# A change to a kernel

A Trainium2 kernel in raw Bass. Each change is traced through the code before it is run; then its result is given, and at the end why.

## The inputs

From the reference program:

~~~python
kernel_name = 'mk_vit_tower_d1_tok_img1024_r4_1e751f'
~~~

The reference program's inputs, by name, type and shape:

~~~text
x: float32 [2, 1, 1024, 256]
L0_tok_W1: float32 [256, 128]
L0_tok_b1: float32 [128]
L0_tok_W2: float32 [128, 1]
L0_tok_b2: float32 [1]
L0_attn_W_kv: float32 [256, 64]
L0_attn_g_kv: float32 [64]
L0_attn_W_kdec: float32 [64, 256]
L0_attn_W_vdec: float32 [64, 256]
L0_attn_W_q: float32 [256, 128]
L0_attn_W_qdec: float32 [128, 256]
L0_attn_W_krope: float32 [256, 512]
L0_attn_W_qrope: float32 [128, 512]
L0_attn_W_o: float32 [256, 256]
L0_ffn_gate_weight: float32 [8, 256]
L0_ffn_gate_up_proj: float32 [8, 512, 256]
L0_ffn_down_proj: float32 [8, 256, 256]
L0_ffn_similarity_matrix: float32 [8, 8]
~~~

## The kernel

This version passes the check below. Parts that the changes do not touch are left out, as marked.

~~~python
from contextlib import ExitStack
import concourse.bass as bass
from concourse import mybir
F32 = mybir.dt.float32
F32R = mybir.dt.float32r
BF16 = mybir.dt.bfloat16
ALU = mybir.AluOpType
ACT = mybir.ActivationFunctionType
AX = mybir.AxisListType
P = 128
B, T, D = 2, 1024, 256
TT = B * T // P
BT = T // P
DC = D // P
HEADS, CON, ROPE = 16, 16, 32
HD = CON + ROPE
J = 4
G = HEADS // J
KVR, QR = 64, 128
E, F = 8, 256
FC = F // P
TOKH = 128
W = 512
FULL = 256
NW = B * T // W
BIG = float(2 ** 100)
LOWEST = -3.0e38
class Chain:
    def __init__(self, eng, sem, base=0):
        self.eng, self.sem, self.base, self.n = eng, sem, base, 0
    def did(self, ins):
        self.n += 1
        ins.then_inc(self.sem, 1)
        return ins
    def settle(self):
        self.eng.wait_ge(self.sem, self.base + self.n)
def head_start(eng, *sems):
    for s in sems:
        eng.sem_inc(s, 1)
def three(pe, out, stat, mov, first=True, last=True):
    (sh, sl), (mh, ml) = stat, mov
    pe.matmul(out, sh, mh, start=first, stop=False)
    pe.matmul(out, sh, ml, start=False, stop=False)
    return pe.matmul(out, sl, mh, start=False, stop=last)
def prepare(nc, d, k):
    with ExitStack() as ctx:
        def sb(name, shape, dt=F32):
            return ctx.enter_context(nc.sbuf_tensor(name, shape, dt))
        def sem(name):
            return ctx.enter_context(nc.semaphore(name))
# ... lines 51 to 59 left out
        ex = sb("ex", [P, TT])
        rs = sb("rs", [P, TT])
        wt = sb("wt", [P, TT])
        stats = sb("stats", [P, TT, 6])
        mv = sb("mv", [P, TT, 2])
        ve = sb("ve", [P, TT])
        sd = sb("sd", [P, TT])
        rstd = sb("rstd", [P, TT])
        xn = xin
# ... lines 69 to 82 left out
        ps = [ctx.enter_context(nc.psum_tensor(f"pa{i}", [P, W], F32)) for i in range(8)]
# ... lines 84 to 87 left out
        diff_ready, exp_ready, var_ready, sd_ready = (sem(n) for n in ("diff_ready", "exp_ready", "var_ready", "sd_ready"))
        xn_ready, turned, xn_turned = (sem(n) for n in ("xn_ready", "turned", "xn_turned"))
# ... lines 90 to 93 left out
        dve_step, pool_step, mask_in = sem("dve_step"), sem("pool_step"), sem("mask_in")
        with nc.Block() as block:
            @block.sync
            def _(sp):
                for c in range(DC):
                    sp.dma_start(xT[:, c, :], d["xT"][c * P:(c + 1) * P, :]).then_inc(xT_in, 16)
                sp.dma_start(w1[:], d["W1"].rearrange("(c p) h -> p c h", p=P)).then_inc(tok_w_in, 16)
                sp.dma_start(b1[:], d["b1"].rearrange("(p a) -> p a", a=1)).then_inc(tok_w_in, 16)
                sp.dma_start(w2[:], d["W2"]).then_inc(tok_w_in, 16)
                sp.dma_start(b2[:], d["b2"].rearrange("(p a) -> p a", a=1).to_broadcast([P, 1])).then_inc(tok_w_in, 16)
                sp.dma_start(xin[:], d["x"].rearrange("(t p) e -> p t e", p=P)).then_inc(x_in, 16)
                sp.dma_start(wq[:], d["W_q"].rearrange("(c p) r -> p c r", p=P)).then_inc(low_w_in, 16)
                sp.dma_start(wkv[:], d["W_kv"].rearrange("(c p) r -> p c r", p=P)).then_inc(low_w_in, 16)
                sp.dma_start(gkv[:], d["g_kv"].rearrange("(a r) -> a r", a=1).to_broadcast([P, KVR])).then_inc(low_w_in, 16)
                sp.dma_start(wkr[:], d["W_krope"].rearrange("(c p) n -> p c n", p=P)).then_inc(dec_w_in, 16)
                sp.dma_start(wqx[:, :, 0:J * ROPE], d["W_qrope"].rearrange("p (g n) -> p g n", g=G)).then_inc(dec_w_in, 16)
                sp.dma_start(wqx[:, :, J * ROPE:J * HD], d["W_qdec"].rearrange("p (g n) -> p g n", g=G)).then_inc(dec_w_in, 16)
                for r in range(2):
                    rows = slice(r * KVR, (r + 1) * KVR)
                    sp.dma_start(wkx[rows, :, 0:J * CON], d["W_kdec"].rearrange("p (g n) -> p g n", g=G)).then_inc(dec_w_in, 16)
                    sp.dma_start(wkx[rows, :, J * CON:], d["W_vdec"].rearrange("p (g n) -> p g n", g=G)).then_inc(dec_w_in, 16)
                sp.dma_start(k["cos"][:], d["cos"].rearrange("(t p) r -> p t r", p=P)).then_inc(tab_in, 16)
                sp.dma_start(k["sin"][:], d["sin"].rearrange("(t p) r -> p t r", p=P)).then_inc(tab_in, 16)
                sp.wait_ge(tab_in, 32)
# ... lines 118 to 277 left out
def kvtmp(k, n):
    return k["kv"][:, n * W:(n + 1) * W]
def chunks():
    for t in range(BT):
        for ck in range(t // 4 + 1):
            yield t, ck, min(W, (t + 1) * P - ck * W)
def steps():
    for c in range(BT // 4):
        for kt in range(4 * c + 4):
            yield c, kt, max(0, kt - 4 * c) * P
CH = list(chunks())
ST = list(steps())
NC, NS = len(CH), len(ST)
RAWS = 4
TILES = ((0, 3), (3, 6), (6, 8), (8, 8))
VALUES = ((0, 3), (3, 5), (5, 9), (9, 12))
NV = len(VALUES)
def slot(tiles):
    first, after = tiles
# ... lines 297 to 313 left out
def attention(nc, k):
    with ExitStack() as ctx:
        def sb(name, shape, dt=F32):
            return ctx.enter_context(nc.sbuf_tensor(name, shape, dt))
        def sem(name):
            return ctx.enter_context(nc.semaphore(name))
        Q0, K0 = 2 * J * ROPE, 2 * J * ROPE + J * CON
        V0 = 2 * J * ROPE + 2 * J * CON
        SCALE = float(1.0 / (float(HD) ** 0.5))
# ... lines 323 to 329 left out
        mx = sb("mx", [P, 2, BT])
# ... lines 331 to 334 left out
        xn, qc, kv, vst, att = (k[n] for n in ("xn", "qc", "kv", "vst", "att"))
        ident, ident_b, mask_qk, mask_kq = (k[n] for n in ("ident", "ident_b", "mask_qk", "mask_kq"))
        prep = [ctx.enter_context(nc.psum_tensor(f"prep{i}", [P, W], F32)) for i in range(2)]
        mxp = [ctx.enter_context(nc.psum_tensor(f"mxp{i}", [P, W], F32)) for i in range(2)]
        sc = [ctx.enter_context(nc.psum_tensor(f"sc{i}", [P, W], F32)) for i in range(2)]
        acc = ctx.enter_context(nc.psum_tensor("acc", [P, W], F32))
        otr = ctx.enter_context(nc.psum_tensor("otr", [P, W], F32))
# ... lines 342 to 347 left out
        def next_half(g, b):
            return (g, 1) if b == 0 else (g + 1, 0)
# ... lines 350 to 376 left out
        with nc.Block() as block:
# ... lines 378 to 393 left out
                def turn(hd, j, b, hh, projected):
                    pe.wait_ge(raw_ready, projected)
                    pe.wait_ge(kst_ready, 1 + hd * 2 + hh)
                    for i in range(4):
                        last = pe.transpose(prep[0][0:2 * HD, i * P:(i + 1) * P],
                                            khl[:, b, 4 * hh + i, j].rearrange("p a r -> p (a r)").bitcast(F32), ident[:])
                    last.then_inc(k_turned, 1)
                    pe.wait_ge(qb_ready, 1 + hd * 2 + hh)
                    for i in range(4):
                        last = pe.transpose(prep[1][0:2 * HD, i * P:(i + 1) * P],
                                            qd[:, b, 4 * hh + i, j].rearrange("p a r -> p (a r)"), ident[:])
                    last.then_inc(q_turned, 1)
# ... lines 406 to 504 left out
            def _(act):
# ... lines 506 to 520 left out
                def operands(hd, r, hh):
# ... lines 522 to 526 left out
                    act.wait_ge(q_turned, 1 + hd * 2 + (hh + 1))
                    act.activation(qa[0:2 * HD, r, cols], prep[1][0:2 * HD, :], ACT.Copy).then_inc(qa_ready, 1)
                def max_rows(hd, r):
                    act.wait_ge(m_turned, hd * 2 + 1)
                    act.activation(qa[2 * HD:2 * HD + 2, r, 0:W], mxp[0][0:2, :], ACT.Copy).then_inc(mrow_ready, 1)
                def exponential(hd, u):
                    lo = ST[u][2]
# ... lines 534 to 536 left out
                    elif u >= 2:
                        act.wait_ge(av_done, 1 + hd * NV)
                    act.activation(prob[:, u, lo:W], sc[u % 2][:, lo:W], ACT.Exp, scale=SCALE).then_inc(exp_done, 1)
                def group(g, last):
                    for hd, half, j, b, events in slots(g, last):
# ... lines 542 to 564 left out
            def _(pool):
                with pool.Fori(0, G - 1) as g:
                    arrange(pool, pool_step, g * 2, g * 2 + 1, 1)
                    arrange(pool, pool_step, g * 2 + 1, g * 2 + 2, 0)
                arrange(pool, pool_step, 2 * G - 2, 2 * G - 1, 1)
            @block.vector
            def _(dve):
                def low_queries(hd, r, hh):
                    cols = slice(hh * W, (hh + 1) * W)
                    dve.wait_ge(qa_ready, hd * 2 + (hh + 1))
                    dve.tensor_tensor(qb[0:2 * HD, r, cols], prep[1][0:2 * HD, :],
                                      qa[0:2 * HD, r, cols].bitcast(F32), ALU.subtract).then_inc(qb_ready, 1)
                def maximum(hd, x):
                    t, ck, w = CH[x]
                    dve.wait_ge(max_ps, hd * NC + (x + 1))
                    dve.tensor_reduce(k["pmax"][:, ck, t:t + 1], mxp[x % 2][:, 0:w], AX.X, ALU.max).then_inc(max_taken, 1)
                def maxima(hd, r):
                    dve.wait_ge(max_taken, 1 + hd * NC + NC)
                    dve.tensor_tensor(mx[:, r], k["pmax"][:, 0, :], k["pmax"][:, 1, :], ALU.max).then_inc(dve_step, 1)
                    dve.wait_ge(dve_step, hd * 2 + 1)
                    dve.tensor_scalar(mcol[:, r, :, 0], mx[:, r], -1.0, None, ALU.mult).then_inc(dve_step, 1)
                    dve.wait_ge(dve_step, hd * 2 + 2)
                    dve.scalar_tensor_tensor(out=mcol[:, r, :, 1], in0=mx[:, r], scalar=-1.0,
                                             in1=mcol[:, r, :, 0].bitcast(F32), op0=ALU.mult, op1=ALU.subtract).then_inc(mcol_ready, 1)
                def max_rows(hd, r):
                    dve.wait_ge(m_turned, hd * 2 + 2)
                    dve.tensor_copy(qa[2 * HD:2 * HD + 2, r, W:2 * W], mxp[1][0:2, :]).then_inc(mrow2_ready, 1)
                def take_output(hd):
                    dve.wait_ge(av_done, 1 + hd * NV + NV)
                    dve.wait_ge(o_turned, 1 + hd)
                    dve.tensor_copy(osb[:], acc[:, 0:2 * P]).then_inc(o_taken, 1)
                def divide(hd, g, j, b):
                    dve.wait_ge(o_turned, 1 + hd + 1)
                    o = otr[:, 0:BT * 32].rearrange("p (t r) -> p t r", t=BT)
                    dve.wait_ge(att_ready, 1 + hd)
                    dve.reciprocal(rcp[:], o[:, :, CON]).then_inc(o_step, 1)
                    dve.wait_ge(o_step, hd + 1)
                    dst = att[:, b * BT:(b + 1) * BT, bass.ds((g * J + j) * CON, CON)]
                    dve.tensor_tensor(dst, o[:, :, 0:CON],
                                      rcp[:].rearrange("p (t a) -> p t a", a=1).to_broadcast([P, BT, CON]),
                                      ALU.mult).then_inc(att_ready, 1)
                def group(g, last):
                    for hd, half, j, b, events in slots(g, last):
# ... lines 608 to 630 left out
def experts(nc, d, k):
    with ExitStack() as ctx:
        def sb(name, shape, dt=F32):
            return ctx.enter_context(nc.sbuf_tensor(name, shape, dt))
        def sem(name):
            return ctx.enter_context(nc.semaphore(name))
        att, h, ident = k["att"], k["h"], k["ident"]
        wo = sb("wo", [P, DC, D])
        attT = sb("attT", [P, DC, B * T])
        stats = sb("stats2", [P, TT, 6])
        mv = sb("mv2", [P, TT, 2])
        ve = sb("ve2", [P, TT])
        sd = sb("sd2", [P, TT])
        rstd = sb("rstd2", [P, TT])
        xn = att
        yT = attT
        yh = sb("yh", [P, DC, B * T], F32R)
        yl = sb("yl", [P, DC, B * T], F32R)
        gw = sb("gw", [P, DC, E])
        gu = sb("gu", [P, 2, DC, 2 * F])
        dn = sb("dn", [P, 2, FC, D])
        guh = sb("guh", [P, 2, DC, 2 * F], F32R)
        gul = sb("gul", [P, 2, DC, 2 * F], F32R)
        dnh = sb("dnh", [P, 2, FC, D], F32R)
        dnl = sb("dnl", [P, 2, FC, D], F32R)
        sg = sb("sg", [P, 2, FC, W])
        hm = sb("hm", [P, 2, FC, W])
        hmh = sb("hmh", [P, 2, FC, W], F32R)
        hml = sb("hml", [P, 2, FC, W], F32R)
        R = {n: sb("r_" + n, [P, TT, E]) for n in ("lg", "ex", "p", "eq", "cd", "f1", "f2", "p2", "wd", "cb")}
        S = {n: sb("s_" + n, [P, TT]) for n in ("mx", "sum", "r", "m1", "m2", "c", "w1", "w2", "t")}
        rank = sb("rank", [P, E])
        M = {n: sb("m_" + n, [P, E, E]) for n in ("sim", "ms", "eq", "cd", "map", "id", "t")}
        V = {n: sb("v_" + n, [P, E]) for n in ("pres", "prim", "neg", "bs", "c", "go", "stay")}
        prod = sb("prod", [P, TT, E, E])
        ones = sb("ones", [P, P])
        iot = sb("iot", [P, E])
        ps = [ctx.enter_context(nc.psum_tensor(f"pc{i}", [P, W], F32)) for i in range(8)]
        (wo_in, gw_in, at_turned, at_ready, o_ps, h_ready, var_ready, sd_ready, xn_ready, y_turned, y_full, y_hi, y_lo,
         lg_ps, lg_max, ex_ready, pres_ready, pres_ps, cb_ready, w_split, gu_ps, sg_ready, hm_ready,
         hmh_ready, hml_ready, w_hi, dn_ps, acc_done, dve_step, pool_step, out_done, const2) = (sem(n) for n in (
             "wo_in", "gw_in", "at_turned", "at_ready", "o_ps", "h_ready", "var2_ready", "sd2_ready", "xn2_ready",
             "y_turned", "y_full", "y_hi", "y_lo", "lg_ps", "lg_max", "ex2_ready", "pres_ready", "pres_ps", "cb_ready",
             "w_split", "gu_ps", "sg_ready", "hm_ready", "hmh_ready", "hml_ready", "w_hi", "dn_ps",
             "acc_done", "dve2_step", "pool2_step", "out_done", "const2"))
        ex_in = [sem(f"ex_in{u}") for u in range(2)]
        with nc.Block() as block:
            @block.sync
            def _(sp):
                sp.dma_start(wo[:], d["W_o"].rearrange("(c p) n -> p c n", p=P)).then_inc(wo_in, 16)
                sp.dma_start(gw[:], d["gateT"].rearrange("(c p) e -> p c e", p=P)).then_inc(gw_in, 16)
                sp.dma_start(M["sim"][:].rearrange("p a b -> p (a b)"),
                             d["sim"].rearrange("a b -> (a b)").rearrange("(o n) -> o n", o=1).to_broadcast([P, E * E])).then_inc(gw_in, 16)
                with sp.Fori(0, E // 2) as e2:
                    for u in range(2):
                        e = e2 * 2 + u
                        sp.wait_ge(w_split, 1 + e2 * 2)
                        sp.dma_start(gu[:, u], d["guT"][bass.ds(e, 1)].rearrange("o (c p) f -> p (o c) f", p=P)).then_inc(ex_in[u], 16)
                        sp.dma_start(dn[:, u], d["dnT"][bass.ds(e, 1)].rearrange("o (c p) f -> p (o c) f", p=P)).then_inc(ex_in[u], 16)
                sp.wait_ge(acc_done, 1 + E * NW)
                sp.dma_start(d["out"].rearrange("(t p) e -> p t e", p=P), h[:]).then_inc(out_done, 16)
                sp.wait_ge(out_done, 16)
            @block.gpsimd
            def _(pool):
                pool.iota(iot[:], pattern=[[-1, E]], base=E, channel_multiplier=0,
                          allow_small_or_imprecise_dtypes=True).then_inc(pool_step, 1)
                pool.memset(M["id"][:], 0.0).then_inc(pool_step, 1)
                pool.wait_ge(pool_step, 2)
                pool.affine_select(out=M["id"][:], in_=M["id"][:], compare_op=ALU.not_equal, fill=1.0,
                                   base=0, pattern=[[1, E], [-1, E]], channel_multiplier=0).then_inc(const2, 1)
                pool.memset(ones[:], 1.0).then_inc(const2, 1)
                head_start(pool, w_split)
                with pool.Fori(0, E // 2) as e2:
                    for u in range(2):
                        e = e2 * 2 + u
                        pool.wait_ge(w_hi, e + 1)
                        pool.tensor_tensor(gul[:, u], gu[:, u], guh[:, u].bitcast(F32), ALU.subtract)
                        pool.tensor_tensor(dnl[:, u], dn[:, u], dnh[:, u].bitcast(F32), ALU.subtract).then_inc(w_split, 1)
            @block.tensor
            def _(pe):
                for n in range(NW):
                    for c in range(DC):
                        m = n * DC + c
                        if m >= 4:
                            pe.wait_ge(at_ready, m - 3)
                        for i in range(4):
                            last = pe.transpose(ps[m % 4][:, i * P:(i + 1) * P], att[:, 4 * n + i, c * P:(c + 1) * P], ident[:])
                        last.then_inc(at_turned, 1)
                pe.wait_ge(wo_in, 16)
                for t in range(TT):
                    pe.wait_ge(at_ready, (t // 4) * DC + 2)
                    if t >= 4:
                        pe.wait_ge(h_ready, t - 3)
                    for c in range(DC):
                        last = pe.matmul(ps[4 + t % 4][:, 0:D], attT[:, c, t * P:(t + 1) * P], wo[:, c, :], start=(c == 0), stop=(c == DC - 1))
                    last.then_inc(o_ps, 1)
                for n in range(NW):
                    pe.wait_ge(xn_ready, 4 * n + 4)
                    for c in range(DC):
                        m = n * DC + c
                        if m >= 4:
                            pe.wait_ge(y_lo, m - 3)
                        for i in range(4):
                            last = pe.transpose(ps[m % 4][:, i * P:(i + 1) * P], xn[:, 4 * n + i, c * P:(c + 1) * P], ident[:])
                        last.then_inc(y_turned, 1)
                pe.wait_ge(gw_in, 32)
                pe.wait_ge(y_full, NW * DC)
                for t in range(TT):
                    for c in range(DC):
                        last = pe.matmul(ps[4][:, t * E:(t + 1) * E], yT[:, c, t * P:(t + 1) * P], gw[:, c, :], start=(c == 0), stop=(c == DC - 1))
                last.then_inc(lg_ps, 1)
                pe.wait_ge(pres_ready, 1)
                pe.wait_ge(const2, 2)
                pe.matmul(ps[5][:, 0:E], ones[:], V["pres"][:], start=True, stop=True).then_inc(pres_ps, 1)
                pe.wait_ge(cb_ready, 1)
                pe.wait_ge(y_lo, NW * DC)
                def up(e, u, n):
                    it = e * NW + n
                    cols = slice(n * W, (n + 1) * W)
                    if n == 0:
                        pe.wait_ge(w_split, 1 + e + 1)
                    pe.wait_ge(hm_ready, 1 + it * FC)
                    for fc in range(FC):
                        for s in range(2):
                            f = slice(s * F + fc * P, s * F + (fc + 1) * P)
                            for c in range(DC):
                                last = three(pe, ps[2 * fc + s][:], (guh[:, u, c, f], gul[:, u, c, f]),
                                             (yh[:, c, cols], yl[:, c, cols]), c == 0, c == DC - 1)
                        last.then_inc(gu_ps, 1)
                def down(e, u, n):
                    it = e * NW + n
                    r = n % 2
                    pe.wait_ge(hml_ready, it * FC + FC)
                    pe.wait_ge(acc_done, 1 + it)
                    for i in range(4):
                        tok = slice(i * P, (i + 1) * P)
                        for fc in range(FC):
                            last = three(pe, ps[4 + i][:, 0:D], (hmh[:, r, fc, tok], hml[:, r, fc, tok]),
                                         (dnh[:, u, fc, :], dnl[:, u, fc, :]), fc == 0, fc == FC - 1)
                        last.then_inc(dn_ps, 1)
                def pair(e2, first):
                    for u in range(2):
                        for n in range(NW):
                            e = e2 * 2 + u
                            up(e, u, n)
                            if n:
                                down(e, u, n - 1)
                            elif not (first and u == 0):
                                down(e - 1, 1 - u, NW - 1)
                pair(0, True)
                with pe.Fori(1, E // 2) as e2:
                    pair(e2, False)
                down(E - 1, 1, NW - 1)
            @block.scalar
            def _(act):
                def high_weights(e2, u, first):
                    act.wait_ge(ex_in[u], e2 * 32 + 32)
                    if not first:
                        act.wait_ge(dn_ps, e2 * (8 * NW) + (u - 1) * (4 * NW))
                        act.wait_ge(w_split, 1 + e2 * 2 + (u - 1))
                    act.activation(guh[:, u], gu[:, u], ACT.Copy)
                    act.activation(dnh[:, u], dn[:, u], ACT.Copy).then_inc(w_hi, 1)
                for n in range(NW):
                    for c in range(DC):
                        m = n * DC + c
                        act.wait_ge(at_turned, m + 1)
                        act.activation(attT[:, c, n * W:(n + 1) * W], ps[m % 4][:], ACT.Copy).then_inc(at_ready, 1)
                act.wait_ge(var_ready, 1)
                act.activation(sd[:], ve[:], ACT.Sqrt).then_inc(sd_ready, 1)
                act.wait_ge(o_ps, TT)
                for n in range(NW):
                    for c in range(DC):
                        m = n * DC + c
                        cols = slice(n * W, (n + 1) * W)
                        act.wait_ge(y_turned, m + 1)
                        act.activation(yT[:, c, cols], ps[m % 4][:], ACT.Copy).then_inc(y_full, 1)
                        act.activation(yh[:, c, cols], ps[m % 4][:], ACT.Copy).then_inc(y_hi, 1)
                act.wait_ge(lg_max, 1)
                act.activation(R["ex"][:], R["lg"][:], ACT.Exp).then_inc(ex_ready, 1)
                def pair(e2, first, more):
                    for u in range(2):
                        for n in range(NW):
                            it = e2 * (2 * NW) + (u * NW + n)
                            r = n % 2
                            for fc in range(FC):
                                act.wait_ge(gu_ps, it * FC + (fc + 1))
                                act.activation(sg[:, r, fc, :], ps[2 * fc][:], ACT.Silu).then_inc(sg_ready, 1)
                            for fc in range(FC):
                                act.wait_ge(hm_ready, 1 + it * FC + (fc + 1))
                                act.activation(hmh[:, r, fc, :], hm[:, r, fc, :], ACT.Copy).then_inc(hmh_ready, 1)
                            if n == 2 and u == 0:
                                high_weights(e2, 1, first)
                            if n == 2 and u == 1 and more:
                                high_weights(e2 + 1, 0, False)
                high_weights(0, 0, True)
                pair(0, True, True)
                with act.Fori(1, E // 2 - 1) as e2:
                    pair(e2, False, True)
                pair(E // 2 - 1, False, False)
            @block.vector
            def _(dve):
                step = Chain(dve, dve_step)
                def did(ins):
                    step.did(ins)
                    step.settle()
                for t in range(TT):
                    dve.wait_ge(o_ps, t + 1)
                    dve.tensor_tensor(h[:, t, :], h[:, t, :], ps[4 + t % 4][:, 0:D], ALU.add).then_inc(h_ready, 1)
                dve.wait_ge(h_ready, TT)
                for t in range(TT):
                    step.did(dve.bn_stats(stats[:, t, :], h[:, t, :]))
                step.settle()
                for t in range(TT):
                    step.did(dve.bn_aggr(mv[:, t, :], stats[:, t, :]))
                step.settle()
                dve.tensor_scalar(ve[:], mv[:, :, 1], 1e-5, None, ALU.add).then_inc(var_ready, 1)
                dve.wait_ge(sd_ready, 1)
                did(dve.reciprocal(rstd[:], sd[:]))
                dve.wait_ge(at_turned, NW * DC)
                for t in range(TT):
                    dve.tensor_scalar(xn[:, t, :], h[:, t, :], mv[:, t, 0:1], rstd[:, t:t + 1],
                                      ALU.subtract, ALU.mult).then_inc(xn_ready, 1)
                for n in range(NW):
                    for c in range(DC):
                        m = n * DC + c
                        cols = slice(n * W, (n + 1) * W)
                        dve.wait_ge(y_hi, m + 1)
                        dve.tensor_tensor(yl[:, c, cols], ps[m % 4][:], yh[:, c, cols].bitcast(F32), ALU.subtract).then_inc(y_lo, 1)
                def wide(s):
                    return S[s][:].rearrange("p (t a) -> p t a", a=1).to_broadcast([P, TT, E])
                def each(v):
                    return v[:].rearrange("p (a e) -> p a e", a=1).to_broadcast([P, TT, E])
                dve.wait_ge(lg_ps, 1)
                lg = ps[4][:, 0:TT * E].rearrange("p (t e) -> p t e", e=E)
                did(dve.tensor_reduce(S["mx"][:], lg, AX.X, ALU.max))
                dve.tensor_tensor(R["lg"][:], lg, wide("mx"), ALU.subtract).then_inc(lg_max, 1)
                dve.wait_ge(ex_ready, 1)
                did(dve.tensor_reduce(S["sum"][:], R["ex"][:], AX.X, ALU.add))
                did(dve.reciprocal(S["r"][:], S["sum"][:]))
                did(dve.tensor_tensor(R["p"][:], R["ex"][:], wide("r"), ALU.mult))
                dve.wait_ge(const2, 2)
                def largest(src, m, f):
                    did(dve.tensor_reduce(S[m][:], R[src][:], AX.X, ALU.max))
                    did(dve.tensor_tensor(R["eq"][:], R[src][:], wide(m), ALU.is_equal))
                    did(dve.tensor_tensor(R["cd"][:], R["eq"][:], each(iot), ALU.mult))
                    did(dve.tensor_reduce(S["c"][:], R["cd"][:], AX.X, ALU.max))
                    did(dve.tensor_tensor(R[f][:], each(iot), wide("c"), ALU.is_equal))
                largest("p", "m1", "f1")
                did(dve.scalar_tensor_tensor(out=R["p2"][:], in0=R["f1"][:], scalar=-2.0, in1=R["p"][:], op0=ALU.mult, op1=ALU.add))
                dve.tensor_reduce(V["pres"][:], R["f1"][:].rearrange("p t e -> p e t"), AX.X, ALU.add).then_inc(pres_ready, 1)
                largest("p2", "m2", "f2")
                did(dve.tensor_tensor(S["t"][:], S["m1"][:], S["m2"][:], ALU.add))
                did(dve.tensor_scalar(S["t"][:], S["t"][:], 1e-12, None, ALU.max))
                did(dve.reciprocal(S["r"][:], S["t"][:]))
# ... lines 885 to 889 left out
                def over_i(v):
                    return v[:].rearrange("p (a e) -> p a e", a=1).to_broadcast([P, E, E])
                def over_j(v):
                    return v[:].rearrange("p (e a) -> p e a", a=1).to_broadcast([P, E, E])
                dve.wait_ge(pres_ps, 1)
                dve.wait_ge(gw_in, 32)
                did(dve.tensor_scalar(V["prim"][:], ps[5][:, 0:E], 0.5, None, ALU.is_ge))
                did(dve.tensor_scalar(V["neg"][:], V["prim"][:], -LOWEST, LOWEST, ALU.mult, ALU.add))
                did(dve.tensor_tensor(M["ms"][:], M["sim"][:], over_i(V["prim"]), ALU.mult))
                did(dve.tensor_tensor(M["ms"][:], M["ms"][:], over_i(V["neg"]), ALU.add))
# ... lines 900 to 912 left out
                step.settle()
                dve.tensor_reduce(R["cb"][:], prod[:], AX.X, ALU.add).then_inc(cb_ready, 1)
                dve.wait_ge(cb_ready, 1)
                head_start(dve, hm_ready, acc_done)
                def gated(it, r):
                    for fc in range(FC):
                        dve.wait_ge(sg_ready, it * FC + (fc + 1))
                        dve.tensor_tensor(hm[:, r, fc, :], sg[:, r, fc, :], ps[2 * fc + 1][:], ALU.mult).then_inc(hm_ready, 1)
                    for fc in range(FC):
                        dve.wait_ge(hmh_ready, it * FC + (fc + 1))
                        dve.tensor_tensor(hml[:, r, fc, :], hm[:, r, fc, :], hmh[:, r, fc, :].bitcast(F32), ALU.subtract).then_inc(hml_ready, 1)
                def add_down(it, e, n):
                    for i in range(4):
                        t = 4 * n + i
                        dve.wait_ge(dn_ps, it * 4 + (i + 1))
                        last = dve.scalar_tensor_tensor(out=h[:, t, :], in0=ps[4 + i][:, 0:D],
                                                        scalar=R["cb"][:, t, bass.ds(e, 1)], in1=h[:, t, :],
                                                        op0=ALU.mult, op1=ALU.add)
                    last.then_inc(acc_done, 1)
                def pair(e2, first):
                    for u in range(2):
                        for n in range(NW):
                            it = e2 * (2 * NW) + (u * NW + n)
                            gated(it, n % 2)
                            if n:
                                add_down(it - 1, e2 * 2 + u, n - 1)
                            elif not (first and u == 0):
                                add_down(it - 1, e2 * 2 + (u - 1), NW - 1)
                pair(0, True)
                with dve.Fori(1, E // 2) as e2:
                    pair(e2, False)
                add_down(E * NW - 1, E - 1, NW - 1)
def tower(nc, d):
    with ExitStack() as ctx:
        def sb(name, shape, dt=F32):
            return ctx.enter_context(nc.sbuf_tensor(name, shape, dt))
# ... lines 949 to 951 left out
            "ident": sb("ident", [P, P]), "ident_b": sb("ident_b", [P, P], BF16),
# ... lines 953 to 955 left out
        with ExitStack() as inner:
            def sbi(name, shape, dt=F32):
                return inner.enter_context(nc.sbuf_tensor(name, shape, dt))
# ... lines 959 to 973 left out
_WEIGHTS = ['L0_tok_W1', 'L0_tok_b1', 'L0_tok_W2', 'L0_tok_b2', 'L0_attn_W_kv', 'L0_attn_g_kv', 'L0_attn_W_kdec',
            'L0_attn_W_vdec', 'L0_attn_W_q', 'L0_attn_W_qdec', 'L0_attn_W_krope', 'L0_attn_W_qrope', 'L0_attn_W_o']
def kernel(**inputs):
# ... lines 977 to 994 left out
    d = {n: nc.dram_tensor("in_" + n, a.shape, mybir.dt.from_np(a.dtype), kind="ExternalInput").ap()
         for n, a in arrays.items()}
    d["out"] = nc.dram_tensor("out_h", (B * T, D), F32, kind="ExternalOutput").ap()
# ... lines 998 to 1001 left out
~~~

## The check

Each version is built for the chip and then run in the instruction-level simulator with its race detector on. The run must end, and the outputs must be finite and agree with the reference within bounds. A version can fail by a data race, a semaphore race, a deadlock, NaN or inf, wrong values, a read of memory that it has not written, or a refusal by the build. The simulator fills memory that was never written with NaN and refuses most reads of bytes that still belong to an earlier tile.

## Change 1, to the kernel above

~~~diff
--- before.py
+++ after.py
@@ -646,7 +646,8 @@
         yT = attT
         yh = sb("yh", [P, DC, B * T], F32R)
         yl = sb("yl", [P, DC, B * T], F32R)
-        gw = sb("gw", [P, DC, E])
+        gw = sb("gw", [P, DC, 32])
+        lgs = sb("lgs", [P, W])
         gu = sb("gu", [P, 2, DC, 2 * F])
         dn = sb("dn", [P, 2, FC, D])
         guh = sb("guh", [P, 2, DC, 2 * F], F32R)
@@ -666,19 +667,23 @@
         ones = sb("ones", [P, P])
         iot = sb("iot", [P, E])
         ps = [ctx.enter_context(nc.psum_tensor(f"pc{i}", [P, W], F32)) for i in range(8)]
+        def quarter(i):
+            return ps[4 + i // 2][:, (i % 2) * D:(i % 2 + 1) * D]
         (wo_in, gw_in, at_turned, at_ready, o_ps, h_ready, var_ready, sd_ready, xn_ready, y_turned, y_full, y_hi, y_lo,
          lg_ps, lg_max, ex_ready, pres_ready, pres_ps, cb_ready, w_split, gu_ps, sg_ready, hm_ready,
-         hmh_ready, hml_ready, w_hi, dn_ps, acc_done, dve_step, pool_step, out_done, const2) = (sem(n) for n in (
+         hmh_ready, hml_ready, w_hi, dn_ps, acc_done, dve_step, pool_step, out_done, const2, gw_zero, gw_ready, lg_raw, lg_taken) = (sem(n) for n in (
              "wo_in", "gw_in", "at_turned", "at_ready", "o_ps", "h_ready", "var2_ready", "sd2_ready", "xn2_ready",
              "y_turned", "y_full", "y_hi", "y_lo", "lg_ps", "lg_max", "ex2_ready", "pres_ready", "pres_ps", "cb_ready",
              "w_split", "gu_ps", "sg_ready", "hm_ready", "hmh_ready", "hml_ready", "w_hi", "dn_ps",
-             "acc_done", "dve2_step", "pool2_step", "out_done", "const2"))
+             "acc_done", "dve2_step", "pool2_step", "out_done", "const2",
+             "gw_zero", "gw_ready", "lg_raw", "lg_taken"))
         ex_in = [sem(f"ex_in{u}") for u in range(2)]
         with nc.Block() as block:
             @block.sync
             def _(sp):
                 sp.dma_start(wo[:], d["W_o"].rearrange("(c p) n -> p c n", p=P)).then_inc(wo_in, 16)
-                sp.dma_start(gw[:], d["gateT"].rearrange("(c p) e -> p c e", p=P)).then_inc(gw_in, 16)
+                sp.wait_ge(gw_zero, 1)
+                sp.dma_start(gw[:, :, 0:E], d["gateT"].rearrange("(c p) e -> p c e", p=P)).then_inc(gw_ready, 16)
                 sp.dma_start(M["sim"][:].rearrange("p a b -> p (a b)"),
                              d["sim"].rearrange("a b -> (a b)").rearrange("(o n) -> o n", o=1).to_broadcast([P, E * E])).then_inc(gw_in, 16)
                 with sp.Fori(0, E // 2) as e2:
@@ -692,6 +697,7 @@
                 sp.wait_ge(out_done, 16)
             @block.gpsimd
             def _(pool):
+                pool.memset(gw[:], 0.0).then_inc(gw_zero, 1)
                 pool.iota(iot[:], pattern=[[-1, E]], base=E, channel_multiplier=0,
                           allow_small_or_imprecise_dtypes=True).then_inc(pool_step, 1)
                 pool.memset(M["id"][:], 0.0).then_inc(pool_step, 1)
@@ -700,12 +706,20 @@
                                    base=0, pattern=[[1, E], [-1, E]], channel_multiplier=0).then_inc(const2, 1)
                 pool.memset(ones[:], 1.0).then_inc(const2, 1)
                 head_start(pool, w_split)
-                with pool.Fori(0, E // 2) as e2:
+                def low_weights(e, u):
+                    pool.wait_ge(w_hi, e + 1)
+                    pool.tensor_tensor(gul[:, u], gu[:, u], guh[:, u].bitcast(F32), ALU.subtract)
+                    pool.tensor_tensor(dnl[:, u], dn[:, u], dnh[:, u].bitcast(F32), ALU.subtract).then_inc(w_split, 1)
+                low_weights(0, 0)
+                for n in range(NW):
+                    for c in range(DC):
+                        cols = slice(n * W, (n + 1) * W)
+                        pool.wait_ge(y_hi, n * DC + (c + 1))
+                        pool.tensor_tensor(yl[:, c, cols], yT[:, c, cols], yh[:, c, cols].bitcast(F32), ALU.subtract).then_inc(y_lo, 1)
+                low_weights(1, 1)
+                with pool.Fori(1, E // 2) as e2:
                     for u in range(2):
-                        e = e2 * 2 + u
-                        pool.wait_ge(w_hi, e + 1)
-                        pool.tensor_tensor(gul[:, u], gu[:, u], guh[:, u].bitcast(F32), ALU.subtract)
-                        pool.tensor_tensor(dnl[:, u], dn[:, u], dnh[:, u].bitcast(F32), ALU.subtract).then_inc(w_split, 1)
+                        low_weights(e2 * 2 + u, u)
             @block.tensor
             def _(pe):
                 for n in range(NW):
@@ -717,38 +731,47 @@
                             last = pe.transpose(ps[m % 4][:, i * P:(i + 1) * P], att[:, 4 * n + i, c * P:(c + 1) * P], ident[:])
                         last.then_inc(at_turned, 1)
                 pe.wait_ge(wo_in, 16)
-                for t in range(TT):
-                    pe.wait_ge(at_ready, (t // 4) * DC + 2)
-                    if t >= 4:
-                        pe.wait_ge(h_ready, t - 3)
-                    for c in range(DC):
-                        last = pe.matmul(ps[4 + t % 4][:, 0:D], attT[:, c, t * P:(t + 1) * P], wo[:, c, :], start=(c == 0), stop=(c == DC - 1))
-                    last.then_inc(o_ps, 1)
-                for n in range(NW):
+                def residual(n):
+                    for t in range(4 * n, 4 * n + 4):
+                        pe.wait_ge(at_ready, n * DC + 2)
+                        if t >= 4:
+                            pe.wait_ge(h_ready, t - 3)
+                        for c in range(DC):
+                            last = pe.matmul(quarter(t % 4), attT[:, c, t * P:(t + 1) * P], wo[:, c, :], start=(c == 0), stop=(c == DC - 1))
+                        last.then_inc(o_ps, 1)
+                def turn(n):
                     pe.wait_ge(xn_ready, 4 * n + 4)
                     for c in range(DC):
                         m = n * DC + c
-                        if m >= 4:
-                            pe.wait_ge(y_lo, m - 3)
+                        if m >= 2:
+                            pe.wait_ge(y_hi, m - 1)
                         for i in range(4):
-                            last = pe.transpose(ps[m % 4][:, i * P:(i + 1) * P], xn[:, 4 * n + i, c * P:(c + 1) * P], ident[:])
+                            last = pe.transpose(ps[6 + m % 2][:, i * P:(i + 1) * P], xn[:, 4 * n + i, c * P:(c + 1) * P], ident[:])
                         last.then_inc(y_turned, 1)
-                pe.wait_ge(gw_in, 32)
-                pe.wait_ge(y_full, NW * DC)
-                for t in range(TT):
+                def logits():
+                    pe.wait_ge(gw_ready, 16)
+                    pe.wait_ge(y_hi, NW * DC)
                     for c in range(DC):
-                        last = pe.matmul(ps[4][:, t * E:(t + 1) * E], yT[:, c, t * P:(t + 1) * P], gw[:, c, :], start=(c == 0), stop=(c == DC - 1))
-                last.then_inc(lg_ps, 1)
-                pe.wait_ge(pres_ready, 1)
-                pe.wait_ge(const2, 2)
-                pe.matmul(ps[5][:, 0:E], ones[:], V["pres"][:], start=True, stop=True).then_inc(pres_ps, 1)
-                pe.wait_ge(cb_ready, 1)
-                pe.wait_ge(y_lo, NW * DC)
+                        for n in range(NW):
+                            last = pe.matmul(ps[6][32 * n:32 * n + 32, :], gw[:, c, :], yT[:, c, n * W:(n + 1) * W],
+                                             start=(c == 0), stop=(c == DC - 1))
+                    last.then_inc(lg_raw, 1)
+                def turn_logits():
+                    pe.wait_ge(lg_taken, 1)
+                    for i in range(4):
+                        last = pe.transpose(ps[7][:, i * P:(i + 1) * P], lgs[:, i * P:(i + 1) * P], ident[:])
+                    last.then_inc(lg_ps, 1)
+                def presence():
+                    pe.wait_ge(pres_ready, 1)
+                    pe.wait_ge(const2, 2)
+                    pe.matmul(ps[6][:, 0:E], ones[:], V["pres"][:], start=True, stop=True).then_inc(pres_ps, 1)
                 def up(e, u, n):
                     it = e * NW + n
                     cols = slice(n * W, (n + 1) * W)
                     if n == 0:
                         pe.wait_ge(w_split, 1 + e + 1)
+                    if isinstance(e, int) and e == 0:
+                        pe.wait_ge(y_lo, DC * (n + 1))
                     pe.wait_ge(hm_ready, 1 + it * FC)
                     for fc in range(FC):
                         for s in range(2):
@@ -765,7 +788,7 @@
                     for i in range(4):
                         tok = slice(i * P, (i + 1) * P)
                         for fc in range(FC):
-                            last = three(pe, ps[4 + i][:, 0:D], (hmh[:, r, fc, tok], hml[:, r, fc, tok]),
+                            last = three(pe, quarter(i), (hmh[:, r, fc, tok], hml[:, r, fc, tok]),
                                          (dnh[:, u, fc, :], dnl[:, u, fc, :]), fc == 0, fc == FC - 1)
                         last.then_inc(dn_ps, 1)
                 def pair(e2, first):
@@ -773,10 +796,23 @@
                         for n in range(NW):
                             e = e2 * 2 + u
                             up(e, u, n)
+                            if first and u == 0 and n == 0:
+                                turn(2)
+                                turn(3)
+                                logits()
+                            elif first and u == 0 and n == 1:
+                                turn_logits()
+                            elif first and u == 0 and n == 2:
+                                presence()
                             if n:
                                 down(e, u, n - 1)
                             elif not (first and u == 0):
                                 down(e - 1, 1 - u, NW - 1)
+                for n in range(3):
+                    residual(n)
+                turn(0)
+                residual(3)
+                turn(1)
                 pair(0, True)
                 with pe.Fori(1, E // 2) as e2:
                     pair(e2, False)
@@ -795,34 +831,51 @@
                         m = n * DC + c
                         act.wait_ge(at_turned, m + 1)
                         act.activation(attT[:, c, n * W:(n + 1) * W], ps[m % 4][:], ACT.Copy).then_inc(at_ready, 1)
-                act.wait_ge(var_ready, 1)
-                act.activation(sd[:], ve[:], ACT.Sqrt).then_inc(sd_ready, 1)
-                act.wait_ge(o_ps, TT)
-                for n in range(NW):
+                def deviation(n):
+                    act.wait_ge(var_ready, n + 1)
+                    act.activation(sd[:, 4 * n:4 * n + 4], ve[:, 4 * n:4 * n + 4], ACT.Sqrt).then_inc(sd_ready, 1)
+                def high_tokens(n):
+                    act.wait_ge(o_ps, 4 * n + 4)
                     for c in range(DC):
                         m = n * DC + c
                         cols = slice(n * W, (n + 1) * W)
                         act.wait_ge(y_turned, m + 1)
-                        act.activation(yT[:, c, cols], ps[m % 4][:], ACT.Copy).then_inc(y_full, 1)
-                        act.activation(yh[:, c, cols], ps[m % 4][:], ACT.Copy).then_inc(y_hi, 1)
-                act.wait_ge(lg_max, 1)
-                act.activation(R["ex"][:], R["lg"][:], ACT.Exp).then_inc(ex_ready, 1)
+                        act.activation(yT[:, c, cols], ps[6 + m % 2][:], ACT.Copy)
+                        act.activation(yh[:, c, cols], ps[6 + m % 2][:], ACT.Copy).then_inc(y_hi, 1)
+                def silus(it, r):
+                    for fc in range(FC):
+                        act.wait_ge(gu_ps, it * FC + (fc + 1))
+                        act.activation(sg[:, r, fc, :], ps[2 * fc][:], ACT.Silu).then_inc(sg_ready, 1)
+                def high_hidden(it, r):
+                    for fc in range(FC):
+                        act.wait_ge(hm_ready, 1 + it * FC + (fc + 1))
+                        act.activation(hmh[:, r, fc, :], hm[:, r, fc, :], ACT.Copy).then_inc(hmh_ready, 1)
                 def pair(e2, first, more):
                     for u in range(2):
                         for n in range(NW):
                             it = e2 * (2 * NW) + (u * NW + n)
-                            r = n % 2
-                            for fc in range(FC):
-                                act.wait_ge(gu_ps, it * FC + (fc + 1))
-                                act.activation(sg[:, r, fc, :], ps[2 * fc][:], ACT.Silu).then_inc(sg_ready, 1)
-                            for fc in range(FC):
-                                act.wait_ge(hm_ready, 1 + it * FC + (fc + 1))
-                                act.activation(hmh[:, r, fc, :], hm[:, r, fc, :], ACT.Copy).then_inc(hmh_ready, 1)
+                            silus(it, n % 2)
+                            if first and u == 0 and n == 1:
+                                act.wait_ge(lg_max, 1)
+                                act.activation(R["ex"][:], R["lg"][:], ACT.Exp).then_inc(ex_ready, 1)
+                            if first and u == 0 and n == 0:
+                                high_tokens(2)
+                                high_tokens(3)
+                            high_hidden(it, n % 2)
+                            if first and u == 0 and n == 0:
+                                act.wait_ge(lg_raw, 1)
+                                act.activation(lgs[:], ps[6][:], ACT.Copy).then_inc(lg_taken, 1)
                             if n == 2 and u == 0:
                                 high_weights(e2, 1, first)
                             if n == 2 and u == 1 and more:
                                 high_weights(e2 + 1, 0, False)
                 high_weights(0, 0, True)
+                deviation(0)
+                deviation(1)
+                high_tokens(0)
+                deviation(2)
+                high_tokens(1)
+                deviation(3)
                 pair(0, True, True)
                 with act.Fori(1, E // 2 - 1) as e2:
                     pair(e2, False, True)
@@ -833,37 +886,58 @@
                 def did(ins):
                     step.did(ins)
                     step.settle()
-                for t in range(TT):
-                    dve.wait_ge(o_ps, t + 1)
-                    dve.tensor_tensor(h[:, t, :], h[:, t, :], ps[4 + t % 4][:, 0:D], ALU.add).then_inc(h_ready, 1)
-                dve.wait_ge(h_ready, TT)
-                for t in range(TT):
-                    step.did(dve.bn_stats(stats[:, t, :], h[:, t, :]))
-                step.settle()
-                for t in range(TT):
-                    step.did(dve.bn_aggr(mv[:, t, :], stats[:, t, :]))
-                step.settle()
-                dve.tensor_scalar(ve[:], mv[:, :, 1], 1e-5, None, ALU.add).then_inc(var_ready, 1)
-                dve.wait_ge(sd_ready, 1)
-                did(dve.reciprocal(rstd[:], sd[:]))
-                dve.wait_ge(at_turned, NW * DC)
-                for t in range(TT):
-                    dve.tensor_scalar(xn[:, t, :], h[:, t, :], mv[:, t, 0:1], rstd[:, t:t + 1],
-                                      ALU.subtract, ALU.mult).then_inc(xn_ready, 1)
-                for n in range(NW):
-                    for c in range(DC):
-                        m = n * DC + c
-                        cols = slice(n * W, (n + 1) * W)
-                        dve.wait_ge(y_hi, m + 1)
-                        dve.tensor_tensor(yl[:, c, cols], ps[m % 4][:], yh[:, c, cols].bitcast(F32), ALU.subtract).then_inc(y_lo, 1)
+                def add_attention(n):
+                    for t in range(4 * n, 4 * n + 4):
+                        dve.wait_ge(o_ps, t + 1)
+                        dve.tensor_tensor(h[:, t, :], h[:, t, :], quarter(t % 4), ALU.add).then_inc(h_ready, 1)
+                add_attention(0)
+                for n in range(NW):
+                    tiles = range(4 * n, 4 * n + 4)
+                    dve.wait_ge(h_ready, 4 * n + 4)
+                    for t in tiles:
+                        step.did(dve.bn_stats(stats[:, t, :], h[:, t, :]))
+                    step.settle()
+                    for t in tiles:
+                        step.did(dve.bn_aggr(mv[:, t, :], stats[:, t, :]))
+                    step.settle()
+                    dve.tensor_scalar(ve[:, 4 * n:4 * n + 4], mv[:, 4 * n:4 * n + 4, 1], 1e-5, None, ALU.add).then_inc(var_ready, 1)
+                    if n + 1 < NW:
+                        add_attention(n + 1)
+                    dve.wait_ge(sd_ready, n + 1)
+                    did(dve.reciprocal(rstd[:, 4 * n:4 * n + 4], sd[:, 4 * n:4 * n + 4]))
+                    if n == 0:
+                        dve.wait_ge(at_turned, NW * DC)
+                    for t in tiles:
+                        dve.tensor_scalar(xn[:, t, :], h[:, t, :], mv[:, t, 0:1], rstd[:, t:t + 1],
+                                          ALU.subtract, ALU.mult).then_inc(xn_ready, 1)
+                def gated(it, r):
+                    for fc in range(FC):
+                        dve.wait_ge(sg_ready, it * FC + (fc + 1))
+                        dve.tensor_tensor(hm[:, r, fc, :], sg[:, r, fc, :], ps[2 * fc + 1][:], ALU.mult).then_inc(hm_ready, 1)
+                    for fc in range(FC):
+                        dve.wait_ge(hmh_ready, it * FC + (fc + 1))
+                        dve.tensor_tensor(hml[:, r, fc, :], hm[:, r, fc, :], hmh[:, r, fc, :].bitcast(F32), ALU.subtract).then_inc(hml_ready, 1)
+                def add_down(it, e, n):
+                    for i in range(4):
+                        t = 4 * n + i
+                        dve.wait_ge(dn_ps, it * 4 + (i + 1))
+                        last = dve.scalar_tensor_tensor(out=h[:, t, :], in0=quarter(i),
+                                                        scalar=R["cb"][:, t, bass.ds(e, 1)], in1=h[:, t, :],
+                                                        op0=ALU.mult, op1=ALU.add)
+                    last.then_inc(acc_done, 1)
+                head_start(dve, hm_ready, acc_done)
+                gated(0, 0)
                 def wide(s):
                     return S[s][:].rearrange("p (t a) -> p t a", a=1).to_broadcast([P, TT, E])
                 def each(v):
                     return v[:].rearrange("p (a e) -> p a e", a=1).to_broadcast([P, TT, E])
                 dve.wait_ge(lg_ps, 1)
-                lg = ps[4][:, 0:TT * E].rearrange("p (t e) -> p t e", e=E)
-                did(dve.tensor_reduce(S["mx"][:], lg, AX.X, ALU.max))
-                dve.tensor_tensor(R["lg"][:], lg, wide("mx"), ALU.subtract).then_inc(lg_max, 1)
+                lg = ps[7][:].rearrange("p (i n e) -> p n i e", n=NW, e=32)[:, :, :, 0:E]
+                def by_bank(v):
+                    return v.rearrange("p (n i) e -> p n i e", n=NW)
+                did(dve.tensor_copy(by_bank(R["p2"][:]), lg))
+                did(dve.tensor_reduce(S["mx"][:], R["p2"][:], AX.X, ALU.max))
+                dve.tensor_tensor(R["lg"][:], R["p2"][:], wide("mx"), ALU.subtract).then_inc(lg_max, 1)
                 dve.wait_ge(ex_ready, 1)
                 did(dve.tensor_reduce(S["sum"][:], R["ex"][:], AX.X, ALU.add))
                 did(dve.reciprocal(S["r"][:], S["sum"][:]))
@@ -878,6 +952,9 @@
                 largest("p", "m1", "f1")
                 did(dve.scalar_tensor_tensor(out=R["p2"][:], in0=R["f1"][:], scalar=-2.0, in1=R["p"][:], op0=ALU.mult, op1=ALU.add))
                 dve.tensor_reduce(V["pres"][:], R["f1"][:].rearrange("p t e -> p e t"), AX.X, ALU.add).then_inc(pres_ready, 1)
+                gated(1, 1)
+                dve.wait_ge(dn_ps, 4)
+                gated(2, 0)
                 largest("p2", "m2", "f2")
                 did(dve.tensor_tensor(S["t"][:], S["m1"][:], S["m2"][:], ALU.add))
                 did(dve.tensor_scalar(S["t"][:], S["t"][:], 1e-12, None, ALU.max))
@@ -892,8 +969,8 @@
                 def over_j(v):
                     return v[:].rearrange("p (e a) -> p e a", a=1).to_broadcast([P, E, E])
                 dve.wait_ge(pres_ps, 1)
-                dve.wait_ge(gw_in, 32)
-                did(dve.tensor_scalar(V["prim"][:], ps[5][:, 0:E], 0.5, None, ALU.is_ge))
+                dve.wait_ge(gw_in, 16)
+                did(dve.tensor_scalar(V["prim"][:], ps[6][:, 0:E], 0.5, None, ALU.is_ge))
                 did(dve.tensor_scalar(V["neg"][:], V["prim"][:], -LOWEST, LOWEST, ALU.mult, ALU.add))
                 did(dve.tensor_tensor(M["ms"][:], M["sim"][:], over_i(V["prim"]), ALU.mult))
                 did(dve.tensor_tensor(M["ms"][:], M["ms"][:], over_i(V["neg"]), ALU.add))
@@ -913,30 +990,18 @@
                 step.settle()
                 dve.tensor_reduce(R["cb"][:], prod[:], AX.X, ALU.add).then_inc(cb_ready, 1)
                 dve.wait_ge(cb_ready, 1)
-                head_start(dve, hm_ready, acc_done)
-                def gated(it, r):
-                    for fc in range(FC):
-                        dve.wait_ge(sg_ready, it * FC + (fc + 1))
-                        dve.tensor_tensor(hm[:, r, fc, :], sg[:, r, fc, :], ps[2 * fc + 1][:], ALU.mult).then_inc(hm_ready, 1)
-                    for fc in range(FC):
-                        dve.wait_ge(hmh_ready, it * FC + (fc + 1))
-                        dve.tensor_tensor(hml[:, r, fc, :], hm[:, r, fc, :], hmh[:, r, fc, :].bitcast(F32), ALU.subtract).then_inc(hml_ready, 1)
-                def add_down(it, e, n):
-                    for i in range(4):
-                        t = 4 * n + i
-                        dve.wait_ge(dn_ps, it * 4 + (i + 1))
-                        last = dve.scalar_tensor_tensor(out=h[:, t, :], in0=ps[4 + i][:, 0:D],
-                                                        scalar=R["cb"][:, t, bass.ds(e, 1)], in1=h[:, t, :],
-                                                        op0=ALU.mult, op1=ALU.add)
-                    last.then_inc(acc_done, 1)
                 def pair(e2, first):
                     for u in range(2):
                         for n in range(NW):
                             it = e2 * (2 * NW) + (u * NW + n)
+                            if first and u == 0 and n < 3:
+                                if n:
+                                    add_down(n - 1, 0, n - 1)
+                                continue
                             gated(it, n % 2)
                             if n:
                                 add_down(it - 1, e2 * 2 + u, n - 1)
-                            elif not (first and u == 0):
+                            else:
                                 add_down(it - 1, e2 * 2 + (u - 1), NW - 1)
                 pair(0, True)
                 with dve.Fori(1, E // 2) as e2:
~~~

### Trace

1. Hunks in order.
- Buffers: `gw` becomes [P, DC, 32]; `lgs` [P, W] is new.
- `quarter(i)` names half a bank: i=0,1 in `ps[4]`, i=2,3 in `ps[5]`. New semaphores are `gw_zero`, `gw_ready`, `lg_raw`, `lg_taken`.
- Sync: the gate load waits for `gw_zero` and signals `gw_ready`; `gw_in` now counts only `sim`.
- Pool: memsets `gw`, computes `yl` from `yT` and `yh`, and peels experts 0 and 1.
- PE: `residual` and `down` write quarters; `turn` uses `ps[6]`/`ps[7]`; logits go to `ps[6]`, their transposes to `ps[7]`, presence to `ps[6]`; turns 2 and 3, logits and presence move into the first pair.
- ACT: square roots per four tiles, high tokens split, `Exp` moved, `lgs` copied.
- DVE: normalisation per group, `gated` 0 to 2 moved forward, logits read from `ps[7]`, residual and down sums read from quarters.

2. Gate weights. Pool zeroes all 32 columns, `gw_zero` reaches 1, then the DMA writes columns 0:8. PE waits `gw_ready` 16, which only that DMA supplies. `sim` has `gw_in` alone, and DVE waits 16. Each wait has one full source, so a partial count from another DMA cannot pass it. Both `gw` parts are written before the matmul.

3. Does the early schedule block? PE `residual(0)` needs no `h_ready`; t=4 needs 1, t=11 needs 8. DVE adds group 0, signals `var_ready` 1, then adds group 1, so `h_ready` reaches 8. ACT's `deviation(0)` gives `sd_ready` 1. DVE writes `xn` 0..3 after `at_turned` 8, PE turns 0, then `residual(3)` needs `h_ready` up to 12, supplied inside DVE n=1. DVE n=2 adds group 3 after `o_ps` 13..16. ACT passes `high_tokens(0)`, `deviation(2)`, `high_tokens(1)` (after `turn(1)`, `xn_ready` 8), `deviation(3)`. No circle here.

4. First pair. PE `up` it=0 needs `w_split` 2 (Pool after `w_hi` 1), `y_lo` 2 and `hm_ready` 1 (head start after DVE's loop). ACT does both silus, then high tokens 2 and 3. PE `turn(2)`, m=4, needs `y_hi` 3; m=7 needs 6; logits need 8. DVE `gated(0,0)` waits `hmh_ready` 2, which ACT supplies after the tokens; ACT then waits `lg_raw`, supplied by logits. PE `up` it=1 needs `hm_ready` 3 and `y_lo` 4, then `turn_logits` needs `lg_taken` 1. All are supplied.

5. Router interleave. ACT's silus for it=1 precede `Exp`; DVE supplies `lg_max`, then `pres_ready`, then `gated(1,1)` makes `hm_ready` 5. PE `down` it=0 has `hml_ready` 2 and `acc_done` 1, giving `dn_ps` 4. `up` it=2 runs, `presence` runs, and `down` it=1 waits `acc_done` 2. DVE passes `dn_ps` 4, `gated(2,0)`, `pres_ps` 1, reaches `cb_ready`, then performs `add_down(0,0,0)`, giving 2. Then `add_down(1,...)` and `gated(3,1)` follow PE order. The printed waits do not deadlock.

6. Does `gated(2,0)` overwrite slot 0 while `down(0)` reads it? `hml` is written after the DVE wait on `dn_ps` 4. ACT writes `hmh` slot 0 after `hm_ready` 6, produced after the same wait. It closes. For it=3, `add_down(1,...)` waits through `dn_ps` 8 before `gated(3,1)`.

7. Pool and weights. `yT` and `yh` are both written by ACT and only the second signals `y_hi`; ACT is a strict FIFO with the semaphore on the second instruction, the same pairing as `guh`/`dnh`. Pool waits m+1, and its operands are SBUF, legal for it. `low_weights(1,1)` needs `w_hi` 2, produced at ACT it=2, which does not need expert 1. Loop totals remain E. `yT` aliases `attT`; `high_tokens(n)` waits `o_ps` 4n+4, so those columns are no longer read.

8. Logit layout. For c=0 and c=1, PE writes `ps[6][32n:32n+32, :]`, M=32, N=512. The Trainium skill's PSUM page makes the zero region bank × quadrant, so four open groups in four quadrants are independent. All 128 partitions are written before `lgs`. Transposing block i gives column 128i+32n+e, and the view picks tile 4n+i in order. Indices agree. `ps[6]` and `ps[7]` were drained by `y_hi` 8; presence follows `lg_taken` through the chain to `pres_ready`.

9. Do quarters lose accumulation bits? In `residual`, t=0 completes c=0,1 before t=1 starts in `ps[4]`. In `down`, quarter 0 finishes six matmuls before quarter 1 starts. A start clears bits, not data, so finished values remain. No wrong sum arises from this alone.

10. Are both halves of a bank used by two engines at once? In `residual`, t=0 writes `ps[4][:, 0:256]` and does `then_inc(o_ps, 1)`. PE immediately issues t=1 to `quarter(1)`, `ps[4][:, 256:512]`; its waits are `at_ready` 2, already met, and none on `h_ready` because `if t >= 4` is false. DVE waits `o_ps` 1 and reads `quarter(0)`. Nothing orders this DVE read with the t=1 write: same bank, all four quadrants, different columns.

11. Do later trips restore the order? t=4 waits `h_ready` 1, the read of t=0, then writes `ps[4][:, 0:256]` while DVE may be reading t=1 from columns 256:512; that read is counted only by `h_ready` 2. t=15 waits 12 and writes `ps[5]` while the t=14 read is released. `down` repeats it: i=0 raises `dn_ps`, PE goes on to i=1 in `ps[4]`, and `add_down` reads quarter 0. `acc_done` guards only the next four quarters. Before the change each i or t%4 had its own bank, `ps[4+i]`, so the same waits sufficed.

12. Does disjointness of columns excuse it? The Trainium skill's PSUM page says a TensorE write and a VectorE access to one bank × quadrant collide even at disjoint columns, and that protection must go by bank, not address. The question stays open in no place: both accesses cover 128 partitions.

13. Space: `gw` grows 192 bytes and `lgs` adds 2048 per partition; the total cannot be formed from the printed lines.

14. Forecast: no deadlock, stale read or wrong index was found. The first fault met is the unordered PE write and DVE read in bank `ps[4]` at t=0/t=1, repeated in every `down`. The printed waits permit it from the first group, so a PSUM bank conflict is expected. The remaining doubt is how strictly the detector treats disjoint columns.

Verdict before the run: it fails with a data race (chance of passing: 27 in 100).

### Result

The version failed with a data race.

~~~text
PsumBankConflict: PSUM bank conflict (core 0): DVE READ(pc4) and the earlier PE WRITE(pc4) both use PSUM bank 4, partitions 0-31, and nothing orders them: the earlier instruction is PE instruction #4436 and engine DVE is only synchronized with PE instructions through #4434.
Prior Instruction I-18684 :  PE Matmult out=[dt.float32@pc4_set+256:[[512, 128], [1, 256]]] in=[dt.float32@wo_set+256:[[512, 128], [1, 256]], dt.float32@attT_set+2176:[[4096, 128], [1, 128]]] start_tensor_calc=False stop_tensor_calc=True tile_size=(128, 128) tile_position=(0, 0)  update:S[o_ps]++1
Current Instruction I-20422 : DVE TensorTensor wait:S[o_ps]>=1 out=[dt.float32@h_set:[[4096, 128], [1, 256]]] in=[dt.float32@h_set:[[4096, 128], [1, 256]], dt.float32@pc4_set:[[512, 128], [1, 256]]] op=AluOpType.add  update:S[h_ready]++1
~~~

## Trying a fix

Steps 10 and 11 found it: `pc4_set+256` in PE #4436 is the t=1 write, while DVE reads t=0 at `o_ps>=1`, synchronized only through #4434. Both bank halves need completion before either read, and both reads before a rewrite; `down` has the same slip.

~~~diff
--- before.py
+++ after.py
@@ -736,5 +736,5 @@
                         pe.wait_ge(at_ready, n * DC + 2)
                         if t >= 4:
-                            pe.wait_ge(h_ready, t - 3)
+                            pe.wait_ge(h_ready, t - 2 - t % 2)
                         for c in range(DC):
                             last = pe.matmul(quarter(t % 4), attT[:, c, t * P:(t + 1) * P], wo[:, c, :], start=(c == 0), stop=(c == DC - 1))
@@ -889,5 +889,5 @@
                 def add_attention(n):
                     for t in range(4 * n, 4 * n + 4):
-                        dve.wait_ge(o_ps, t + 1)
+                        dve.wait_ge(o_ps, t + 2 - t % 2)
                         dve.tensor_tensor(h[:, t, :], h[:, t, :], quarter(t % 4), ALU.add).then_inc(h_ready, 1)
                 add_attention(0)
@@ -921,5 +921,5 @@
                     for i in range(4):
                         t = 4 * n + i
-                        dve.wait_ge(dn_ps, it * 4 + (i + 1))
+                        dve.wait_ge(dn_ps, it * 4 + (i + 2 - i % 2))
                         last = dve.scalar_tensor_tensor(out=h[:, t, :], in0=quarter(i),
                                                         scalar=R["cb"][:, t, bass.ds(e, 1)], in1=h[:, t, :],
~~~

DVE reads start after both halves of a bank are written, and residual rewrites wait for both reads. `acc_done` already covers both banks between calls of `down`. The largest residual counts stay `h_ready` 12 and `o_ps` 16, and each second half is issued without needing the first half's read, so no new circle appears. A hidden fault in the quadrant matmuls or the logits view remains possible, but a pass is more likely. Chance of passing: 82 in 100.

The patched version passed the check.

The run confirms the three changed waits together; the patched version was not run on a chip, and neither the `down` hunk nor the `h_ready` hunk was tested alone. The patch cures the fault and keeps the packed quarters. It gives up the overlap of a read of one half with the PE write to the other half of that bank, while the other bank stays free.

## Why change 1 failed

The rule comes from the message and from the Trainium skill's PSUM page: two engines are kept apart per bank × quadrant, not per column. Before the change each of the four outputs had its own bank, so one completion count per read and one read count per rewrite were enough.

A chip would be harmed whenever the accesses overlap: the PSUM page measures collisions at disjoint columns, with status 1004 and mostly wrong data for the reader. This kernel on a chip: not run.

The trace in hindsight. Step 10 decided it, with the write-back direction in step 11: t=4 waits only 1. The t=15 example of step 11 is also true, but it is step 10's direction again: `o_ps` 15 releases the t=14 read while PE may write t=15 into the same bank.

Step 14's "repeated in every `down`" is false for it=0: `dve.wait_ge(dn_ps, 4)` before `gated(2,0)` already covers all four quarters that `add_down(0,0,0)` reads. Step 11's "`down` repeats it" holds from it=1, where DVE waits 5 while PE may write the next quarter. The patched version waits for both halves there too.

The result settles step 14's doubt: the detector does object to disjoint columns.

To carry over. When outputs that had a PSUM bank each are packed two to a bank, recheck the waits in both directions. Where the halves share 32-partition quadrants, a read of one half by another engine and a write to the other half must be ordered, whichever comes first. The patch lets the reader wait until both halves are written and the next writer until both are read; another order that keeps the two accesses apart satisfies the rule as well.
